# A change to a kernel

A Trainium2 kernel in raw Bass. Each change is traced through the code before it is run; then its result is given, and at the end why.

## The inputs

The reference program's inputs, by name, type and shape:

~~~text
L0_attn_x: float32 [2, 1024, 128]
L0_attn_norm_w: float32 [128]
L0_attn_Wq: float32 [128, 128]
L0_attn_Wk: float32 [128, 128]
L0_attn_Wv: float32 [128, 128]
L0_attn_Wqf: float32 [8, 16]
L0_attn_Wkf: float32 [8, 16]
L0_attn_Wout: float32 [256, 128]
L0_ffn_Wgate: float32 [128, 8]
L0_ffn_bgate: float32 [8]
L0_ffn_W1: float32 [8, 128, 256]
L0_ffn_b1: float32 [8, 256]
L0_ffn_W2: float32 [8, 128, 256]
L0_ffn_b2: float32 [8, 256]
L0_ffn_Wg: float32 [8, 256, 256]
L0_ffn_bg: float32 [8, 256]
L0_ffn_Wl: float32 [8, 256, 256]
L0_ffn_bl: float32 [8, 256]
L0_ffn_W3: float32 [8, 256, 128]
L0_ffn_b3: float32 [8, 128]
~~~

## The kernel

This version passes the check below. Parts that the changes do not touch are left out, as marked.

~~~python
from contextlib import ExitStack
import numpy as np
import concourse.bass as bass
from concourse import mybir
ALU = mybir.AluOpType
ACT = mybir.ActivationFunctionType
AX = mybir.AxisListType
F32 = mybir.dt.float32
BF16 = mybir.dt.bfloat16
B, T, D = 2, 1024, 128
H, HD = 16, 8
WINDOW = 64
CH = 128
NC = B * T // CH
GC = 4
NG = NC // GC
GT = GC * CH
UNITS = 4
UD = HD + 1
NF = UD * (UD + 1) // 2
FS = 48
PR = 2 * FS
NP = H // 2
SLOTS = [(0, 2), (1, 1), (2, 0), (0, 1), (1, 0), (0, 0)]
RUNS = [(0, 0, 0, 3), (3, 0, 1, 2), (5, 0, 2, 1)]
KP = HD * len(SLOTS)
ROW_VALID, ROW_ONE = KP + WINDOW, KP + WINDOW + 1
KR = KP + WINDOW + 2
BIG = -1.0e30
E, F = 8, 256
TOPK = 2
N = B * T
REGION = N + CH
ROW = D + 2 * E
NT = TOPK * N // CH + E
RESULTS = TOPK * N
EPS_LN, EPS_RMS, EPS_LIN = 1e-5, 1e-6, 1e-6
def constants():
# ... lines 39 to 41 left out
    sums = np.zeros((KR, 2, PR), np.float32)
# ... lines 43 to 56 left out
    keep = np.ones((128, NC + 1), np.float32)
# ... lines 58 to 70 left out
    c["iota8"] = np.tile(np.arange(E, dtype=np.float32), (128, 1))
    c["region0"] = np.tile(np.arange(E, dtype=np.float32) * REGION, (128, 1))
# ... lines 73 to 76 left out
    c["tiles"] = np.arange(NT, dtype=np.float32)[None]
# ... lines 78 to 85 left out
def build(nc, ins, con, out):
    with ExitStack() as ctx:
        sb = lambda n, s, d=F32: ctx.enter_context(nc.sbuf_tensor(n, s, d))
        sem = lambda n: ctx.enter_context(nc.semaphore(n))
        dram = lambda n, s, d=F32: nc.dram_tensor(n, s, d).ap()
        qa_parts = dram("qa_parts", (3, HD, 2, H, N), BF16)
# ... lines 92 to 94 left out
        ident = sb("ident", [128, 128])
        identb = sb("identb", [128, 128], BF16)
        sums = sb("sums", [KR, 2, PR], BF16)
        blockdiag = sb("blockdiag", [D, D])
        statemask = sb("statemask", [PR, 4 * UD])
        keep = sb("keep", [128, NC + 1])
        norm_w = sb("norm_w", [D, 1])
        wq = sb("wq", [D, D])
        wqT = sb("wqT", [D, D])
        wkv = sb("wkv", [D, 2, D])
        wout = sb("wout", [D, 2, D])
        wfeat = sb("wfeat", [16, 2, D])
        mblk = sb("mblk", [D, D])
        wa = sb("wa", [D, D])
        minus_half = sb("minus_half", [128, NC])
        x_all = sb("x_all", [CH, NC, D])
        stats = sb("stats", [CH, NC, 6])
        mv = sb("mv", [CH, NC, 2])
        vareps = sb("vareps", [CH, 2, NC])
        rstd = sb("rstd", [CH, NC])
        rboth = sb("rboth", [CH, NC])
        xscale = sb("xscale", [CH, NC])
        xbias = sb("xbias", [CH, NC])
        h_tok = sb("h_tok", [CH, GC, D])
        hT = sb("hT", [D, WINDOW + N])
        kv_tok = sb("kv_tok", [CH, NC, 3, D])
        rest = sb("rest", [D, 3, GT])
        w12_ = sb("w12", [D, E * 2 * F])
        wgl_ = sb("wgl", [128, E * 2 * 2 * F])
        qa = wgl_[:, 0:3 * N].bitcast(BF16).rearrange("p (a s t) -> p a s t", a=2, s=3)
# ... lines 125 to 128 left out
        u_tok = sb("u_tok", [CH, H, UD])
        usum = sb("usum", [CH, H])
        ut = sb("ut", [CH, H, UD])
        phik = sb("phik", [CH, 2, H, FS])
        v1 = sb("v1", [CH, 2, 2, H, 32])
        state = sb("state", [PR, H, 32])
# ... lines 135 to 151 left out
        wgate = sb("wgate", [D, E])
        bgate = sb("bgate", [128, E])
        iota8 = sb("iota8", [128, E])
        tokid = sb("tokid", [CH, NC])
        before = sb("before", [128, 128], BF16)
        ones = sb("ones", [128, 128], BF16)
        count = sb("count", [128, E])
        region0 = sb("region0", [128, E])
# ... lines 160 to 175 left out
        padrows = sb("padrows", [CH, ROW])
        tiles = sb("tiles", [1, NT])
# ... lines 178 to 185 left out
        w12 = w12_[:].rearrange("p (e f) -> p e f", e=E)
        wgl = wgl_[:].rearrange("p (e k f) -> p e k f", e=E, k=2)
        b12 = sb("b12", [128, E, 2 * F])
        b3 = sb("b3", [128, E, D])
# ... lines 190 to 205 left out
        res = [ks_[:].rearrange("p a w h t -> p (a w h t)").bitcast(F32)[:, 2048 * k:2048 * (k + 1)].rearrange("p (c d) -> p c d", c=NC) for k in range(2)]
        ps = ctx.enter_context(nc.psum_tensor("ps", [128, 8, 512], F32))
        SQ, ST, A, OUT0, OUT1, PHI, KV, TR = range(8)
        w_in, c_in, s_in = sem("w_in"), sem("c_in"), sem("s_in")
        x_in = [sem(f"x_in{g}") for g in range(NG)]
        zeroed = sem("zeroed")
        wstep, wstep_c = sem("wstep"), sem("wstep_c")
        mv_ready, ve_ready, pow_ready, rb_ready, h_ready = (sem(n) for n in ("mv_ready", "ve_ready", "pow_ready", "rb_ready", "h_ready"))
        hps_ready, hT_ready = sem("hps_ready"), sem("hT_ready")
        proj_ready, part0, rest1, part1, part2 = (sem(n) for n in ("proj_ready", "part0", "rest1", "part1", "part2"))
        kv_proj, kv_copied = sem("kv_proj"), sem("kv_copied")
        parts_out = [sem(f"parts_out{g}") for g in range(NG)]
        stack_in = [sem("stack_in0"), sem("stack_in1")]
        sq_ready, max_done, nh_done, mneg_ready = sem("sq_ready"), sem("max_done"), sem("nh_done"), sem("mneg_ready")
# ... lines 220 to 222 left out
        st_ready, exp_done, out_ready, evac_done = sem("st_ready"), sem("exp_done"), sem("out_ready"), sem("evac_done")
        t_lin, t_win, t_cat, cat_copied, wout_ready = (sem(n) for n in ("t_lin", "t_win", "t_cat", "cat_copied", "wout_ready"))
        z1, z2, norm_lin, norm_win = sem("z1"), sem("z2"), sem("norm_lin"), sem("norm_win")
        xaffine, xh_ready, x1_ready, st2_done, mv2_ready, ve2_ready, rstd2_ready, h2_ready = (
            sem(n) for n in ("xaffine", "xh_ready", "x1_ready", "st2_done", "mv2_ready", "ve2_ready", "rstd2_ready", "h2_ready"))
# ... lines 228 to 236 left out
        e_in, b_in = sem("e_in"), sem("b_in")
# ... lines 238 to 244 left out
        def settle(engine):
            engine.wait_ge(settled, 1)
        def computed(engine, value):
            if not isinstance(value, int):
                value = engine.snap(engine.to_reg(value))
            settle(engine)
            return value
# ... lines 252 to 254 left out
            def run(j, k, i, known, at):
                for d in places:
                    if at + d not in known and (not isinstance(j, int) or 0 <= j + d < NT):
                        known[at + d] = engine.value_load(table[0:1, 0, bass.ds(j + d, 1)], min_val=0, max_val=E - 1)
                step(j, k, turns(i, k), lambda d: known[at + d])
# ... lines 260 to 267 left out
            for j in range(NT - 4, NT + 2):
                run(j, j % 4, j // 4, known, j)
        x_dram = ins["x"].rearrange("b (c p) d -> p (b c) d", p=CH)
        N_W, N_C = 9, 16
        WRITES = 9
        STACKS = 16 * 3 * len(RUNS)
        split = lambda n: ins[n].rearrange("(a e) f -> a e f", a=1).to_broadcast([128, E, ins[n].shape[1]])
        def part_of(g, t, part):
            if t == 1:
                return kp[:, part, bass.ds(g * GT + WINDOW, GT)]
            return qa[:, t // 2, part, bass.ds(g * GT, GT)]
        def pad_regions(engine, experts):
            engine.wait_ge(tail_ready, 1)
            for e in experts:
                row = engine.value_load(tail_i[0:1, e:e + 1], min_val=0, max_val=E * REGION - CH)
                engine.dma_start(routed[bass.ds(row, CH), :], padrows[:]).then_inc(padded, 16)
        block = ctx.enter_context(nc.Block())
        @block.sync
        def _(sp):
            for g in range(NG):
                sp.dma_start(x_all[:, g * GC:(g + 1) * GC], x_dram[:, g * GC:(g + 1) * GC]).then_inc(x_in[g], 16)
            sp.wait_ge(w_in, 16 * N_W)
            for dst, name in ((identb, "identb"), (sums, "sums"), (statemask, "statemask"), (keep, "keep"), (iota8, "iota8"),
                              (region0, "region0"), (tokid, "tokid"), (before, "before"), (ones, "ones"), (padrows, "padrows"),
                              (tiles, "tiles"), (count, "region0")):
                sp.dma_start(dst[:].rearrange("r a f -> r (a f)") if name == "sums" else dst[:], con[name]).then_inc(c_in, 16)
            sp.dma_start(wout[:, 0, :], ins["Wout"][0:D, :]).then_inc(c_in, 16)
            sp.dma_start(wout[:, 1, :], ins["Wout"][D:2 * D, :]).then_inc(c_in, 16)
            sp.dma_start(wgate[:], ins["Wgate"]).then_inc(c_in, 16)
            sp.dma_start(bgate[:], ins["bgate"].rearrange("(a e) -> a e", a=1).to_broadcast([128, E])).then_inc(c_in, 16)
            for p in range(2):
                sp.dma_start(qs[KP:KR, p], con["qrows"]).then_inc(s_in, 16)
                sp.dma_start(as_[KP:KR, p], con["arows"]).then_inc(s_in, 16)
                for w in range(2):
                    sp.dma_start(ks[KP:KR, p, w], con["krows"]).then_inc(s_in, 16)
            sp.dma_start(b12[:, :, 0:F], split("b1")).then_inc(b_in, 16)
            sp.dma_start(b12[:, :, F:], split("b2")).then_inc(b_in, 16)
            sp.dma_start(b3[:], split("b3")).then_inc(b_in, 16)
            def write_parts(g):
                sp.wait_ge(part2, 3 * (g + 1))
                for p in range(3):
                    for t in range(2):
                        sp.dma_start(qa_parts[p, :, t, :, g * GT:(g + 1) * GT].rearrange("d h t -> h d t"),
                                     qa[:, t, p, g * GT:(g + 1) * GT]).then_inc(parts_out[g], 16)
                    lo = WINDOW + g * GT if g else 0
                    sp.dma_start(k_parts[2 - p, :, :, lo:WINDOW + (g + 1) * GT].rearrange("d h t -> h d t"),
                                 kp[:, p, lo:WINDOW + (g + 1) * GT]).then_inc(parts_out[g], 16)
            def load_stack(c, p, i):
                if not isinstance(c, int) or c >= 2:
                    sp.wait_ge(out_ready, UNITS * (2 * i + p - 1))
                for s, qp, kpp, n in RUNS:
                    rows = slice(HD * s, HD * (s + n))
                    sp.dma_start(qas[rows, p].rearrange("r a h t -> r (a h) t"),
                                 qa_parts[qp:qp + n, :, :, :, bass.ds(c * CH, CH)].rearrange("s d a h t -> (s d) (a h) t")).then_inc(stack_in[p], 16)
                    for w in range(2):
                        sp.dma_start(ks[rows, p, w],
                                     k_parts[kpp:kpp + n, :, :, bass.ds(c * CH + w * WINDOW, CH)].rearrange("s d h t -> (s d) h t")).then_inc(stack_in[p], 16)
                if p == 0:
                    sp.dma_start(ks[ROW_VALID:ROW_VALID + 1, p, 0], con["valid"][bass.ds(c, 1)]).then_inc(stack_in[p], 16)
            write_parts(0)
            sp.wait_ge(parts_out[0], 16 * WRITES)
            sp.wait_ge(s_in, 16 * 8)
            load_stack(0, 0, 0)
            load_stack(1, 1, 0)
            for g in range(1, NG):
                write_parts(g)
            for g in range(1, NG):
                sp.wait_ge(parts_out[g], 16 * WRITES)
            for c in range(2, 4):
                load_stack(c, c % 2, c // 2)
            with sp.Fori(2, NC // 2) as i:
                for p in range(2):
                    load_stack(i * 2 + p, p, i)
            sp.wait_ge(phik_ready, NC)
            sp.dma_start(bgl[:, :, 0:F], split("bg")).then_inc(b_in, 16)
            sp.dma_start(bgl[:, :, F:], split("bl")).then_inc(b_in, 16)
            for k in range(2):
                sp.dma_start(w3[:, :, k, :], ins["W3"][:, k * 128:(k + 1) * 128, :].rearrange("e d f -> d e f")).then_inc(b_in, 16)
            sp.dma_start(routed[E * REGION:E * REGION + CH, :], padrows[:]).then_inc(padded, 16)
            pad_regions(sp, range(0, E // 2))
            sp.wait_ge(table_ready, 1)
# ... lines 349 to 364 left out
            for g in range(NG):
                for k in range(2):
                    lo = k * N + g * GT
                    sp.dma_start(res[k][:, g * GC:(g + 1) * GC], results[lo:lo + GT, :].rearrange("(c p) d -> p c d", p=CH)).then_inc(res_in[g], 16)
            for g in range(NG):
                sp.wait_ge(out_sum, g + 1)
                sp.dma_start(out.rearrange("b (c p) d -> p (b c) d", p=CH)[:, g * GC:(g + 1) * GC], x_all[:, g * GC:(g + 1) * GC]).then_inc(done, 16)
            sp.wait_ge(done, 16 * NG)
        @block.tensor
        def _(pe):
            mm = nc.tensor.matmul
            pe.wait_ge(w_in, 16 * N_W)
            mm(ps[:, TR, 0:D], wfeat[:, 0, :], wfeat[:, 1, :], start=True, stop=True).then_inc(wstep, 1)
            pe.wait_ge(wstep_c, 1)
            mm(ps[:, A, 0:D], wqT[:], mblk[:], start=True, stop=True).then_inc(wstep, 1)
            def transposes(g):
                pe.wait_ge(h_ready, g + 1)
                if not isinstance(g, int) or g:
                    pe.wait_ge(hT_ready, g)
                for cc in range(GC):
                    t = nc.tensor.transpose(ps[:, TR, cc * CH:(cc + 1) * CH], h_tok[:, cc, :], ident[:])
                t.then_inc(hps_ready, 1)
            def group(g, last):
                pe.wait_ge(hT_ready, g + 1)
                pe.wait_ge(wstep_c, 2)
                for t, w in enumerate((wq[:], wkv[:, 0, :], wa[:])):
                    if not isinstance(g, int) or g:
                        pe.wait_ge(rest1, 3 * (g - 1) + t + 1)
                    mm(ps[:, SQ + t, :], w, hT[:, bass.ds(g * GT + WINDOW, GT)], start=True, stop=True).then_inc(proj_ready, 1)
                if not last:
                    transposes(g + 1)
                for cc in range(GC):
                    bank, lo = OUT0 + cc % 2, g * GT + cc * CH
                    if not isinstance(g, int) or g or cc > 1:
                        pe.wait_ge(kv_copied, GC * g + cc - 1)
                    mm(ps[:, bank, 0:2 * D], hT[:, lo + WINDOW:lo + WINDOW + CH], wkv[:].rearrange("p a d -> p (a d)"),
                       start=True, stop=True)
                    mm(ps[:, bank, 2 * D:3 * D], hT[:, lo:lo + CH], wkv[:, 1, :],
                       start=True, stop=True).then_inc(kv_proj, 1)
            transposes(0)
            for g in range(NG):
                group(g, g == NG - 1)
            pe.wait_ge(kv_copied, NC)
            pe.wait_ge(rest1, 3 * NG)
            pe.wait_ge(c_in, 16 * N_C)
            def post(c, u, p):
                static = isinstance(c, int)
                has = [not static or 0 <= c - k < NC for k in range(4)]
                if u == 0 and has[1]:
                    pe.wait_ge(evac_done, UNITS * c)
                    if not static or c > 1:
                        pe.wait_ge(x1_ready, c - 1)
# ... lines 417 to 598 left out
        @block.scalar
        def _(act):
            a_ = nc.scalar.activation
            for dst, src in ((wfeat[:, 0, :], ins["WqfT"]), (wfeat[:, 1, :], ins["WkfT"]), (blockdiag[:], con["blockdiag"]), (wqT[:], ins["WqT"]),
                             (ident[:], con["ident"]), (norm_w[:], ins["norm_w"].rearrange("(d a) -> d a", a=1)), (wq[:], ins["Wq"]),
                             (wkv[:, 0, :], ins["Wk"]), (wkv[:, 1, :], ins["Wv"])):
                act.dma_start(dst, src).then_inc(w_in, 16)
            act.wait_ge(w_in, 16 * N_W)
            act.wait_ge(wstep, 2)
            nc.scalar.mul(wa[:], ps[:, A, 0:D], 0.5).then_inc(wstep_c, 1)
            def normed(g):
                act.wait_ge(hps_ready, g + 1)
                a_(hT[:, bass.ds(g * GT + WINDOW, GT)], ps[:, TR, :], ACT.Copy, scale=norm_w[:, 0:1]).then_inc(hT_ready, 1)
            def group(g, last):
                for t in range(3):
                    act.wait_ge(proj_ready, 3 * g + t + 1)
                    a_(part_of(g, t, 0), ps[:, SQ + t, :], ACT.Copy, scale=float(HD) ** -0.5 if t == 0 else 1.0).then_inc(part0, 1)
                for t in range(3):
                    act.wait_ge(rest1, 3 * g + t + 1)
                    nc.scalar.copy(part_of(g, t, 1), rest[:, t, :]).then_inc(part1, 1)
                if not last:
                    normed(g + 1)
                for cc in range(GC):
                    act.wait_ge(kv_proj, g * GC + cc + 1)
                    nc.scalar.copy(kv_tok[:, bass.ds(g * GC + cc, 1)].rearrange("p a w d -> p (a w d)"),
                                   ps[:, OUT0 + cc % 2, 0:3 * D]).then_inc(kv_copied, 1)
            normed(0)
            group(0, False)
            with act.Fori(1, NG - 1) as g:
                group(g, False)
            group(NG - 1, True)
            def post(c, u):
                static = isinstance(c, int)
                has = [not static or 0 <= c - k < NC for k in range(4)]
                if u == 0 and has[3]:
                    act.wait_ge(r_gap, c - 2)
                    a_(egap[:], gap[:], ACT.Exp).then_inc(r_egap, 1)
                if u == 1 and has[1]:
                    if not static or c > 1:
                        act.wait_ge(x1_ready, c - 1)
                    a_(xh[:], x_all[:, bass.ds(c - 1, 1), :].rearrange("p a d -> p (a d)"), ACT.Identity,
                       scale=xscale[:, bass.ds(c - 1, 1)], bias=xbias[:, bass.ds(c - 1, 1)]).then_inc(xh_ready, 1)
                if u == 2 and (has[1] or has[2]):
                    lo, hi = (0 if has[1] else 2), (3 if has[2] else 2)
                    act.wait_ge(t_cat, c)
                    nc.scalar.copy(catT[:, lo:hi].rearrange("p k t -> p (k t)"), ps[:, TR, lo * CH:hi * CH]).then_inc(cat_copied, 1)
# ... lines 645 to 651 left out
            def chunk(c, p):
                for u in range(UNITS):
                    n = c * UNITS + u
                    early = isinstance(n, int)
                    j, hf = u // 2, u % 2
                    bank = OUT0 + u % 2
                    if not (early and c == 0):
                        post(c, u)
                    act.wait_ge(st_ready, n + 1)
                    a_(pmat[:, u % 2].rearrange("p g t -> p (g t)"), ps[:, ST, :], ACT.Exp).then_inc(exp_done, 1)
                    if not early or c < NC - 1 or u < 3:
                        squares(n + 1, (u + 1) % 4)
                    act.wait_ge(out_ready, n + 1)
                    if u == 0 and (not early or n > 4):
                        act.wait_ge(t_win, c - 1)
                    nc.scalar.copy(linT[:, p, u, :], ps[:, bank, 0:CH])
                    nc.scalar.copy(winT[:, p, 2 * hf:2 * hf + 2, j * WINDOW:(j + 1) * WINDOW],
                                   ps[:, bank, CH:2 * CH].rearrange("p (s t) -> p s t", s=2)).then_inc(evac_done, 1)
            act.wait_ge(xaffine, 1)
            squares(0, 0)
            weights = [(w12[:, :, 0:F], ins["W1"]), (w12[:, :, F:], ins["W2"])] + [
                (wgl[:, :, k, lo:lo + F], ins[n][:, k * 128:(k + 1) * 128, :]) for k in range(2) for lo, n in ((0, "Wg"), (F, "Wl"))]
            def weights_in(some):
                for dst, src in some:
                    act.dma_start(dst, src.rearrange("e d f -> d e f")).then_inc(e_in, 16)
            for c in range(4):
                chunk(c, c % 2)
                if c == 0:
                    for g in range(NG):
                        act.wait_ge(parts_out[g], 16 * WRITES)
                weights_in(weights[c:c + 1])
            with act.Fori(2, NC // 2 - 1) as i:
                for p in range(2):
                    chunk(i * 2 + p, p)
            for c in range(NC - 2, NC):
                chunk(c, c % 2)
                weights_in(weights[4 + c - (NC - 2):][:1])
            for c in range(NC, NC + 3):
                for u in range(UNITS):
                    post(c, u)
# ... lines 692 to 721 left out
        def _(dve):
            v = nc.vector
            v.memset(hT[:, 0:WINDOW], 0.0).then_inc(settled, 1)
            for c in range(NC):
                if c % GC == 0:
                    dve.wait_ge(x_in[c // GC], 16)
                v.bn_stats(stats[:, c, :], x_all[:, c, :]).then_inc(mv_ready, 1)
            for c in range(NC):
                if c % GC == 0:
                    dve.wait_ge(mv_ready, NC)
                v.bn_aggr(mv[:, c, :], stats[:, c, :]).then_inc(mv_ready, 1)
            dve.wait_ge(mv_ready, 2 * NC)
            var = mv[:, :, 1]
            v.tensor_scalar(vareps[:, 0, :], var, EPS_LN, None, ALU.add).then_inc(ve_ready, 1)
            dve.wait_ge(pow_ready, 1)
            v.tensor_tensor(rboth[:], rstd[:], rstd[:], ALU.mult).then_inc(rb_ready, 1)
            v.scalar_tensor_tensor(out=xbias[:], in0=mv[:, :, 0], scalar=-1.0, in1=rstd[:], op0=ALU.mult, op1=ALU.mult)
            v.tensor_scalar(xscale[:], rstd[:], 1.0, None, ALU.add).then_inc(xaffine, 1)
            dve.wait_ge(rb_ready, 1)
            v.tensor_tensor(rboth[:], rboth[:], var, ALU.mult).then_inc(rb_ready, 1)
            dve.wait_ge(rb_ready, 2)
            v.tensor_scalar(vareps[:, 1, :], rboth[:], EPS_RMS, None, ALU.add).then_inc(ve_ready, 1)
            dve.wait_ge(w_in, 16 * N_W)
            dve.wait_ge(wstep, 1)
            v.tensor_tensor(mblk[:], ps[:, TR, 0:D], blockdiag[:], ALU.mult).then_inc(wstep_c, 1)
            dve.wait_ge(pow_ready, 2)
            v.tensor_tensor(rboth[:], vareps[:, 1, :], rstd[:], ALU.mult).then_inc(rb_ready, 1)
            dve.wait_ge(rb_ready, 3)
            def key_features(c, p):
                static = isinstance(c, int)
                if not static or c > 1:
                    dve.wait_ge(out_ready, UNITS * (c - 1))
                    dve.wait_ge(phik_ready, c)
                if not static or c:
                    dve.wait_ge(cross_ready, c)
                if static and c < 2:
                    dve.wait_ge(kv_copied, NC if c else GC)
                v.tensor_copy(v1[:, p, 1, :, 0:HD], kv_tok[:, bass.ds(c, 1), 1, :].rearrange("p a (h d) -> p (a h) d", h=H))
                v.tensor_copy(v1[:, p, 0, :, 0:HD], kv_tok[:, bass.ds(c, 1), 2, :].rearrange("p a (h d) -> p (a h) d", h=H))
                v.tensor_copy(u_tok[:, :, 1:UD], kv_tok[:, bass.ds(c, 1), 0, :].rearrange("p a (h d) -> p (a h) d", h=H)).then_inc(us, 1)
                dve.wait_ge(us, c * 2 + 1)
                v.tensor_reduce(usum[:], u_tok[:], AX.X, ALU.add).then_inc(us, 1)
                dve.wait_ge(us, c * 2 + 2)
                v.scalar_tensor_tensor(out=ut[:], in0=u_tok[:], scalar=2.0, in1=usum[:].to_broadcast([CH, H, UD]),
                                       op0=ALU.mult, op1=ALU.subtract).then_inc(ut_done, 1)
                dve.wait_ge(ut_done, c + 1)
                v.tensor_tensor(phik[:, p, :, 0:UD], ut[:], u_tok[:], ALU.mult).then_inc(phik_ready, 1)
            def rows(g):
                if not isinstance(g, int) or g:
                    dve.wait_ge(hps_ready, g)
                for cc in range(GC):
                    at = bass.ds(g * GC + cc, 1)
                    t = v.tensor_scalar(h_tok[:, cc, :], x_all[:, at, :].rearrange("p a d -> p (a d)"),
                                        mv[:, at, 0:1].rearrange("p a d -> p (a d)"), rboth[:, at], ALU.subtract, ALU.mult)
                t.then_inc(h_ready, 1)
            def group(g, last):
                if not last:
                    rows(g + 1)
                for t in range(3):
                    dve.wait_ge(part0, 3 * g + t + 1)
                    if t == 0 and (not isinstance(g, int) or g):
                        dve.wait_ge(part2, 3 * g)
                    v.scalar_tensor_tensor(out=rest[:, t, :], in0=ps[:, SQ + t, :], scalar=float(HD) ** -0.5 if t == 0 else 1.0,
                                           in1=part_of(g, t, 0), op0=ALU.mult, op1=ALU.subtract).then_inc(rest1, 1)
                for t in range(3):
                    dve.wait_ge(part1, 3 * g + t + 1)
                    v.tensor_tensor(part_of(g, t, 2), rest[:, t, :], part_of(g, t, 1), ALU.subtract).then_inc(part2, 1)
            rows(0)
            dve.wait_ge(zeroed, 7)
            group(0, False)
            key_features(0, 0)
            with dve.Fori(1, NG - 1) as g:
                group(g, False)
            group(NG - 1, True)
            dve.wait_ge(c_in, 16 * N_C)
            def post(c, u, p, i):
                static = isinstance(c, int)
                has = [not static or 0 <= c - k < NC for k in range(4)]
                tr = ps[:, TR, :].rearrange("p (h f) -> p h f", f=32)
                z3 = zrec[:].rearrange("p (h a) -> p h a", a=1)
                if u == 0:
                    n = c - 2
                    if has[3]:
                        dve.wait_ge(r_egap, n)
                        v.tensor_scalar(wsum[:], egap[:], 1.0, None, ALU.add).then_inc(r_ws, 1)
                    if has[1]:
                        dve.wait_ge(t_lin, c)
                        v.tensor_scalar(z3, tr[:, :, HD:UD], EPS_LIN, None, ALU.add).then_inc(z1, 1)
                    if has[3]:
                        dve.wait_ge(r_ws, n)
# ... lines 812 to 1025 left out
            for g in range(NG):
                at = slice(g * GC, (g + 1) * GC)
                dve.wait_ge(res_in[g], 32)
                v.tensor_tensor(res[0][:, at], res[0][:, at], res[1][:, at], ALU.add).then_inc(res_sum, 1)
                dve.wait_ge(res_sum, g + 1)
                v.tensor_tensor(x_all[:, at], x_all[:, at], res[0][:, at], ALU.add).then_inc(out_sum, 1)
        @block.gpsimd
        def _(pool):
            q = nc.gpsimd
            q.memset(minus_half[:], -0.5).then_inc(zeroed, 1)
            q.memset(v1[:], 0.0).then_inc(zeroed, 1)
            q.memset(kp[:, :, 0:WINDOW], 0.0).then_inc(zeroed, 1)
            q.memset(state[:], 0.0).then_inc(zeroed, 1)
            q.memset(phik[:], 0.0).then_inc(zeroed, 1)
            q.memset(u_tok[:, :, 0:1], 1.0).then_inc(zeroed, 1)
            pool.wait_ge(zeroed, 6)
            q.memset(v1[:, :, :, :, HD:HD + 1], 1.0).then_inc(zeroed, 1)
            for k in range(2):
                pool.wait_ge(ve_ready, k + 1)
                q.tensor_tensor(rstd[:] if k == 0 else vareps[:, 1, :], vareps[:, k, :], minus_half[:], ALU.pow).then_inc(pow_ready, 1)
            def cross_products(c, p, part):
                if part == 0:
                    pool.wait_ge(us, computed(pool, c * 2 + 1))
                at = UD
                for dl in range(1, UD):
# ... lines 1051 to 1058 left out
            def post(c, u, p, i):
                static = isinstance(c, int)
                has = [not static or 0 <= c - k < NC for k in range(4)]
                if u == 1 and has[3]:
                    if not static or c > 4:
                        pool.wait_ge(scattered[1 - p], computed(pool, 32 * (i - 2 + p)))
                    pool.wait_ge(h2_ready, computed(pool, c - 2))
                    q.tensor_copy(routed_row[:, 1 - p, 0:D], h2[:, 1 - p, :]).then_inc(staged, 1)
                if u == 3 and has[1]:
                    pool.wait_ge(ve2_ready, computed(pool, c))
                    q.tensor_tensor(rstd2[:], ve2[:], minus_half[:, 0:1], ALU.pow).then_inc(rstd2_ready, 1)
                if u == 3 and has[3]:
                    pool.wait_ge(r_slot, computed(pool, c - 2))
                    pool.wait_ge(r_row, computed(pool, c - 2))
                    pool.wait_ge(staged, computed(pool, c - 2))
                    scatter(1 - p, 0)
                    if static and c == NC + 2:
                        scatter(1 - p, 1)
                if u == 0 and (not static or 0 <= c - 4 < NC - 1):
                    scatter(p, 1)
            def chunk(c, p, i):
                first = isinstance(c, int) and c == 0
                for u in range(UNITS):
                    n = c * UNITS + u
                    pool.wait_ge(square_done, computed(pool, n + 1))
                    q.affine_select(out=amat[:, u % 2], in_=amat[:, u % 2], compare_op=ALU.is_ge, fill=0.0, base=0,
                                    pattern=[[0, 4], [1, CH]], channel_multiplier=-1).then_inc(amask_ready, 1)
                    if u >= 2 and not (isinstance(c, int) and c == NC - 1):
                        cross_products(c + 1, 1 - p, u - 2)
                    if not first:
                        post(c, u, p, i)
# ... lines 1090 to 1108 left out
_NAMES = {"x": "L0_attn_x", "norm_w": "L0_attn_norm_w", "Wq": "L0_attn_Wq", "Wk": "L0_attn_Wk", "Wv": "L0_attn_Wv", "Wout": "L0_attn_Wout",
          **{n: "L0_ffn_" + n for n in ("Wgate", "bgate", "W1", "b1", "W2", "b2", "Wg", "bg", "Wl", "bl", "W3", "b3")}}
def kernel(**inputs):
# ... lines 1112 to 1115 left out
    arrays["WqfT"] = np.ascontiguousarray(np.tile(np.transpose(inputs["L0_attn_Wqf"]), (1, H)))
    arrays["WkfT"] = np.ascontiguousarray(np.tile(np.transpose(inputs["L0_attn_Wkf"]), (1, H)))
    con = constants()
    nc = _bacc.Bacc("TRN2", target_bir_lowering=False, num_devices=1)
    feed, ins, cin = {}, {}, {}
    for group, aps, pre in ((arrays, ins, "in_"), (con, cin, "const_")):
        for k, a in group.items():
            feed[pre + k] = a
            aps[k] = nc.dram_tensor(pre + k, a.shape, mybir.dt.from_np(a.dtype), kind="ExternalInput").ap()
    out = nc.dram_tensor("out", (B, T, D), F32, kind="ExternalOutput").ap()
# ... lines 1126 to 1129 left out
~~~

## The check

Each version is built for the chip and then run in the instruction-level simulator with its race detector on. The run must end, and the outputs must be finite and agree with the reference within bounds. A version can fail by a data race, a semaphore race, a deadlock, NaN or inf, wrong values, a read of memory that it has not written, or a refusal by the build. The simulator fills memory that was never written with NaN and refuses most reads of bytes that still belong to an earlier tile.

## Change 1, to the kernel above

~~~diff
--- before.py
+++ after.py
@@ -206,14 +206,14 @@
         res = [ks_[:].rearrange("p a w h t -> p (a w h t)").bitcast(F32)[:, 2048 * k:2048 * (k + 1)].rearrange("p (c d) -> p c d", c=NC) for k in range(2)]
         ps = ctx.enter_context(nc.psum_tensor("ps", [128, 8, 512], F32))
         SQ, ST, A, OUT0, OUT1, PHI, KV, TR = range(8)
-        w_in, c_in, s_in = sem("w_in"), sem("c_in"), sem("s_in")
+        i_in, n_in, w_in, f_in, c_in, r_in, s_in = (sem(n) for n in ("i_in", "n_in", "w_in", "f_in", "c_in", "r_in", "s_in"))
         x_in = [sem(f"x_in{g}") for g in range(NG)]
         zeroed = sem("zeroed")
         wstep, wstep_c = sem("wstep"), sem("wstep_c")
         mv_ready, ve_ready, pow_ready, rb_ready, h_ready = (sem(n) for n in ("mv_ready", "ve_ready", "pow_ready", "rb_ready", "h_ready"))
         hps_ready, hT_ready = sem("hps_ready"), sem("hT_ready")
         proj_ready, part0, rest1, part1, part2 = (sem(n) for n in ("proj_ready", "part0", "rest1", "part1", "part2"))
-        kv_proj, kv_copied = sem("kv_proj"), sem("kv_copied")
+        kv_proj, kv_even, kv_odd = sem("kv_proj"), sem("kv_even"), sem("kv_odd")
         parts_out = [sem(f"parts_out{g}") for g in range(NG)]
         stack_in = [sem("stack_in0"), sem("stack_in1")]
         sq_ready, max_done, nh_done, mneg_ready = sem("sq_ready"), sem("max_done"), sem("nh_done"), sem("mneg_ready")
@@ -268,8 +268,8 @@
             for j in range(NT - 4, NT + 2):
                 run(j, j % 4, j // 4, known, j)
         x_dram = ins["x"].rearrange("b (c p) d -> p (b c) d", p=CH)
-        N_W, N_C = 9, 16
-        WRITES = 9
+        N_W, N_F, N_C, N_R = 3, 4, 4, 12
+        WRITES = 6
         STACKS = 16 * 3 * len(RUNS)
         split = lambda n: ins[n].rearrange("(a e) f -> a e f", a=1).to_broadcast([128, E, ins[n].shape[1]])
         def part_of(g, t, part):
@@ -286,35 +286,35 @@
         def _(sp):
             for g in range(NG):
                 sp.dma_start(x_all[:, g * GC:(g + 1) * GC], x_dram[:, g * GC:(g + 1) * GC]).then_inc(x_in[g], 16)
-            sp.wait_ge(w_in, 16 * N_W)
-            for dst, name in ((identb, "identb"), (sums, "sums"), (statemask, "statemask"), (keep, "keep"), (iota8, "iota8"),
-                              (region0, "region0"), (tokid, "tokid"), (before, "before"), (ones, "ones"), (padrows, "padrows"),
-                              (tiles, "tiles"), (count, "region0")):
-                sp.dma_start(dst[:].rearrange("r a f -> r (a f)") if name == "sums" else dst[:], con[name]).then_inc(c_in, 16)
-            sp.dma_start(wout[:, 0, :], ins["Wout"][0:D, :]).then_inc(c_in, 16)
-            sp.dma_start(wout[:, 1, :], ins["Wout"][D:2 * D, :]).then_inc(c_in, 16)
-            sp.dma_start(wgate[:], ins["Wgate"]).then_inc(c_in, 16)
-            sp.dma_start(bgate[:], ins["bgate"].rearrange("(a e) -> a e", a=1).to_broadcast([128, E])).then_inc(c_in, 16)
+            for dst, src in ((wfeat[:, 0, :], ins["WqfT"]), (wfeat[:, 1, :], ins["WkfT"]), (blockdiag[:], con["blockdiag"]), (wqT[:], ins["WqT"])):
+                sp.dma_start(dst, src).then_inc(f_in, 16)
             for p in range(2):
                 sp.dma_start(qs[KP:KR, p], con["qrows"]).then_inc(s_in, 16)
                 sp.dma_start(as_[KP:KR, p], con["arows"]).then_inc(s_in, 16)
                 for w in range(2):
                     sp.dma_start(ks[KP:KR, p, w], con["krows"]).then_inc(s_in, 16)
-            sp.dma_start(b12[:, :, 0:F], split("b1")).then_inc(b_in, 16)
-            sp.dma_start(b12[:, :, F:], split("b2")).then_inc(b_in, 16)
-            sp.dma_start(b3[:], split("b3")).then_inc(b_in, 16)
+            for dst, name in ((identb, "identb"), (sums, "sums"), (statemask, "statemask"), (keep, "keep")):
+                sp.dma_start(dst[:].rearrange("r a f -> r (a f)") if name == "sums" else dst[:], con[name]).then_inc(c_in, 16)
+            def router_in():
+                for dst, name in ((iota8, "iota8"), (region0, "region0"), (tokid, "tokid"), (before, "before"), (ones, "ones"),
+                                  (padrows, "padrows"), (tiles, "tiles"), (count, "region0")):
+                    sp.dma_start(dst[:], con[name]).then_inc(r_in, 16)
+                sp.dma_start(wout[:, 0, :], ins["Wout"][0:D, :]).then_inc(r_in, 16)
+                sp.dma_start(wout[:, 1, :], ins["Wout"][D:2 * D, :]).then_inc(r_in, 16)
+                sp.dma_start(wgate[:], ins["Wgate"]).then_inc(r_in, 16)
+                sp.dma_start(bgate[:], ins["bgate"].rearrange("(a e) -> a e", a=1).to_broadcast([128, E])).then_inc(r_in, 16)
             def write_parts(g):
                 sp.wait_ge(part2, 3 * (g + 1))
                 for p in range(3):
-                    for t in range(2):
-                        sp.dma_start(qa_parts[p, :, t, :, g * GT:(g + 1) * GT].rearrange("d h t -> h d t"),
-                                     qa[:, t, p, g * GT:(g + 1) * GT]).then_inc(parts_out[g], 16)
+                    sp.dma_start(qa_parts[p, :, :, :, g * GT:(g + 1) * GT].rearrange("d a h t -> h d a t"),
+                                 qa[:, :, p, g * GT:(g + 1) * GT]).then_inc(parts_out[g], 16)
                     lo = WINDOW + g * GT if g else 0
                     sp.dma_start(k_parts[2 - p, :, :, lo:WINDOW + (g + 1) * GT].rearrange("d h t -> h d t"),
                                  kp[:, p, lo:WINDOW + (g + 1) * GT]).then_inc(parts_out[g], 16)
-            def load_stack(c, p, i):
-                if not isinstance(c, int) or c >= 2:
-                    sp.wait_ge(out_ready, UNITS * (2 * i + p - 1))
+            def load_stack(c):
+                p = c % 2
+                if c >= 2:
+                    sp.wait_ge(out_ready, UNITS * (c - 1))
                 for s, qp, kpp, n in RUNS:
                     rows = slice(HD * s, HD * (s + n))
                     sp.dma_start(qas[rows, p].rearrange("r a h t -> r (a h) t"),
@@ -327,17 +327,22 @@
             write_parts(0)
             sp.wait_ge(parts_out[0], 16 * WRITES)
             sp.wait_ge(s_in, 16 * 8)
-            load_stack(0, 0, 0)
-            load_stack(1, 1, 0)
-            for g in range(1, NG):
+            load_stack(0)
+            write_parts(1)
+            load_stack(1)
+            router_in()
+            for g in range(2, NG):
                 write_parts(g)
             for g in range(1, NG):
                 sp.wait_ge(parts_out[g], 16 * WRITES)
-            for c in range(2, 4):
-                load_stack(c, c % 2, c // 2)
-            with sp.Fori(2, NC // 2) as i:
-                for p in range(2):
-                    load_stack(i * 2 + p, p, i)
+            pieces = [(w12[:, :, 0:F], ins["W1"].rearrange("e d f -> d e f"), e_in), (w12[:, :, F:], ins["W2"].rearrange("e d f -> d e f"), e_in)] + [
+                (wgl[:, :, k, lo:lo + F], ins[n][:, k * 128:(k + 1) * 128, :].rearrange("e d f -> d e f"), e_in)
+                for k in range(2) for lo, n in ((0, "Wg"), (F, "Wl"))] + [
+                (b12[:, :, 0:F], split("b1"), b_in), (b12[:, :, F:], split("b2"), b_in), (b3[:], split("b3"), b_in)]
+            for c in range(2, NC):
+                load_stack(c)
+                for dst, src, got in pieces[c - 3:c - 2] if c >= 3 else ():
+                    sp.dma_start(dst, src).then_inc(got, 16)
             sp.wait_ge(phik_ready, NC)
             sp.dma_start(bgl[:, :, 0:F], split("bg")).then_inc(b_in, 16)
             sp.dma_start(bgl[:, :, F:], split("bl")).then_inc(b_in, 16)
@@ -373,10 +378,11 @@
         @block.tensor
         def _(pe):
             mm = nc.tensor.matmul
-            pe.wait_ge(w_in, 16 * N_W)
-            mm(ps[:, TR, 0:D], wfeat[:, 0, :], wfeat[:, 1, :], start=True, stop=True).then_inc(wstep, 1)
-            pe.wait_ge(wstep_c, 1)
-            mm(ps[:, A, 0:D], wqT[:], mblk[:], start=True, stop=True).then_inc(wstep, 1)
+            def weights_folded():
+                pe.wait_ge(f_in, 16 * N_F)
+                mm(ps[:, KV, 0:D], wfeat[:, 0, :], wfeat[:, 1, :], start=True, stop=True).then_inc(wstep, 1)
+                pe.wait_ge(wstep_c, 1)
+                mm(ps[:, PHI, 0:D], wqT[:], mblk[:], start=True, stop=True).then_inc(wstep, 1)
             def transposes(g):
                 pe.wait_ge(h_ready, g + 1)
                 if not isinstance(g, int) or g:
@@ -386,29 +392,37 @@
                 t.then_inc(hps_ready, 1)
             def group(g, last):
                 pe.wait_ge(hT_ready, g + 1)
-                pe.wait_ge(wstep_c, 2)
+                if not g:
+                    pe.wait_ge(w_in, 16 * N_W)
                 for t, w in enumerate((wq[:], wkv[:, 0, :], wa[:])):
                     if not isinstance(g, int) or g:
                         pe.wait_ge(rest1, 3 * (g - 1) + t + 1)
+                    if not g and t == 2:
+                        weights_folded()
+                        pe.wait_ge(wstep_c, 2)
                     mm(ps[:, SQ + t, :], w, hT[:, bass.ds(g * GT + WINDOW, GT)], start=True, stop=True).then_inc(proj_ready, 1)
                 if not last:
                     transposes(g + 1)
                 for cc in range(GC):
                     bank, lo = OUT0 + cc % 2, g * GT + cc * CH
                     if not isinstance(g, int) or g or cc > 1:
-                        pe.wait_ge(kv_copied, GC * g + cc - 1)
+                        pe.wait_ge((kv_even, kv_odd)[cc % 2], (GC * g + cc) // 2)
                     mm(ps[:, bank, 0:2 * D], hT[:, lo + WINDOW:lo + WINDOW + CH], wkv[:].rearrange("p a d -> p (a d)"),
                        start=True, stop=True)
                     mm(ps[:, bank, 2 * D:3 * D], hT[:, lo:lo + CH], wkv[:, 1, :],
                        start=True, stop=True).then_inc(kv_proj, 1)
+            pe.wait_ge(i_in, 16)
             transposes(0)
             for g in range(NG):
                 group(g, g == NG - 1)
-            pe.wait_ge(kv_copied, NC)
+            pe.wait_ge(kv_even, NC // 2)
+            pe.wait_ge(kv_odd, NC // 2)
             pe.wait_ge(rest1, 3 * NG)
             pe.wait_ge(c_in, 16 * N_C)
             def post(c, u, p):
                 static = isinstance(c, int)
+                if static and c == 1 and u == 0:
+                    pe.wait_ge(r_in, 16 * N_R)
                 has = [not static or 0 <= c - k < NC for k in range(4)]
                 if u == 0 and has[1]:
                     pe.wait_ge(evac_done, UNITS * c)
@@ -599,18 +613,19 @@
         @block.scalar
         def _(act):
             a_ = nc.scalar.activation
-            for dst, src in ((wfeat[:, 0, :], ins["WqfT"]), (wfeat[:, 1, :], ins["WkfT"]), (blockdiag[:], con["blockdiag"]), (wqT[:], ins["WqT"]),
-                             (ident[:], con["ident"]), (norm_w[:], ins["norm_w"].rearrange("(d a) -> d a", a=1)), (wq[:], ins["Wq"]),
-                             (wkv[:, 0, :], ins["Wk"]), (wkv[:, 1, :], ins["Wv"])):
+            act.dma_start(ident[:], con["ident"]).then_inc(i_in, 16)
+            act.dma_start(norm_w[:], ins["norm_w"].rearrange("(d a) -> d a", a=1)).then_inc(n_in, 16)
+            for dst, src in ((wq[:], ins["Wq"]), (wkv[:, 0, :], ins["Wk"]), (wkv[:, 1, :], ins["Wv"])):
                 act.dma_start(dst, src).then_inc(w_in, 16)
-            act.wait_ge(w_in, 16 * N_W)
-            act.wait_ge(wstep, 2)
-            nc.scalar.mul(wa[:], ps[:, A, 0:D], 0.5).then_inc(wstep_c, 1)
+            act.wait_ge(n_in, 16)
             def normed(g):
                 act.wait_ge(hps_ready, g + 1)
                 a_(hT[:, bass.ds(g * GT + WINDOW, GT)], ps[:, TR, :], ACT.Copy, scale=norm_w[:, 0:1]).then_inc(hT_ready, 1)
             def group(g, last):
                 for t in range(3):
+                    if not g and t == 2:
+                        act.wait_ge(wstep, 2)
+                        nc.scalar.mul(wa[:], ps[:, PHI, 0:D], 0.5).then_inc(wstep_c, 1)
                     act.wait_ge(proj_ready, 3 * g + t + 1)
                     a_(part_of(g, t, 0), ps[:, SQ + t, :], ACT.Copy, scale=float(HD) ** -0.5 if t == 0 else 1.0).then_inc(part0, 1)
                 for t in range(3):
@@ -618,15 +633,12 @@
                     nc.scalar.copy(part_of(g, t, 1), rest[:, t, :]).then_inc(part1, 1)
                 if not last:
                     normed(g + 1)
-                for cc in range(GC):
+                for cc in range(0, GC, 2):
                     act.wait_ge(kv_proj, g * GC + cc + 1)
-                    nc.scalar.copy(kv_tok[:, bass.ds(g * GC + cc, 1)].rearrange("p a w d -> p (a w d)"),
-                                   ps[:, OUT0 + cc % 2, 0:3 * D]).then_inc(kv_copied, 1)
+                    nc.scalar.copy(kv_tok[:, g * GC + cc].rearrange("p w d -> p (w d)"), ps[:, OUT0, 0:3 * D]).then_inc(kv_even, 1)
             normed(0)
-            group(0, False)
-            with act.Fori(1, NG - 1) as g:
-                group(g, False)
-            group(NG - 1, True)
+            for g in range(NG):
+                group(g, g == NG - 1)
             def post(c, u):
                 static = isinstance(c, int)
                 has = [not static or 0 <= c - k < NC for k in range(4)]
@@ -669,23 +681,13 @@
                                    ps[:, bank, CH:2 * CH].rearrange("p (s t) -> p s t", s=2)).then_inc(evac_done, 1)
             act.wait_ge(xaffine, 1)
             squares(0, 0)
-            weights = [(w12[:, :, 0:F], ins["W1"]), (w12[:, :, F:], ins["W2"])] + [
-                (wgl[:, :, k, lo:lo + F], ins[n][:, k * 128:(k + 1) * 128, :]) for k in range(2) for lo, n in ((0, "Wg"), (F, "Wl"))]
-            def weights_in(some):
-                for dst, src in some:
-                    act.dma_start(dst, src.rearrange("e d f -> d e f")).then_inc(e_in, 16)
             for c in range(4):
                 chunk(c, c % 2)
-                if c == 0:
-                    for g in range(NG):
-                        act.wait_ge(parts_out[g], 16 * WRITES)
-                weights_in(weights[c:c + 1])
             with act.Fori(2, NC // 2 - 1) as i:
                 for p in range(2):
                     chunk(i * 2 + p, p)
             for c in range(NC - 2, NC):
                 chunk(c, c % 2)
-                weights_in(weights[4 + c - (NC - 2):][:1])
             for c in range(NC, NC + 3):
                 for u in range(UNITS):
                     post(c, u)
@@ -722,31 +724,27 @@
         def _(dve):
             v = nc.vector
             v.memset(hT[:, 0:WINDOW], 0.0).then_inc(settled, 1)
-            for c in range(NC):
-                if c % GC == 0:
-                    dve.wait_ge(x_in[c // GC], 16)
-                v.bn_stats(stats[:, c, :], x_all[:, c, :]).then_inc(mv_ready, 1)
-            for c in range(NC):
-                if c % GC == 0:
-                    dve.wait_ge(mv_ready, NC)
-                v.bn_aggr(mv[:, c, :], stats[:, c, :]).then_inc(mv_ready, 1)
-            dve.wait_ge(mv_ready, 2 * NC)
             var = mv[:, :, 1]
-            v.tensor_scalar(vareps[:, 0, :], var, EPS_LN, None, ALU.add).then_inc(ve_ready, 1)
-            dve.wait_ge(pow_ready, 1)
-            v.tensor_tensor(rboth[:], rstd[:], rstd[:], ALU.mult).then_inc(rb_ready, 1)
-            v.scalar_tensor_tensor(out=xbias[:], in0=mv[:, :, 0], scalar=-1.0, in1=rstd[:], op0=ALU.mult, op1=ALU.mult)
-            v.tensor_scalar(xscale[:], rstd[:], 1.0, None, ALU.add).then_inc(xaffine, 1)
-            dve.wait_ge(rb_ready, 1)
-            v.tensor_tensor(rboth[:], rboth[:], var, ALU.mult).then_inc(rb_ready, 1)
-            dve.wait_ge(rb_ready, 2)
-            v.tensor_scalar(vareps[:, 1, :], rboth[:], EPS_RMS, None, ALU.add).then_inc(ve_ready, 1)
-            dve.wait_ge(w_in, 16 * N_W)
-            dve.wait_ge(wstep, 1)
-            v.tensor_tensor(mblk[:], ps[:, TR, 0:D], blockdiag[:], ALU.mult).then_inc(wstep_c, 1)
-            dve.wait_ge(pow_ready, 2)
-            v.tensor_tensor(rboth[:], vareps[:, 1, :], rstd[:], ALU.mult).then_inc(rb_ready, 1)
-            dve.wait_ge(rb_ready, 3)
+            def statistics(g):
+                at = slice(g * GC, (g + 1) * GC)
+                dve.wait_ge(x_in[g], 16)
+                for c in range(g * GC, (g + 1) * GC):
+                    t = v.bn_stats(stats[:, c, :], x_all[:, c, :])
+                t.then_inc(mv_ready, 1)
+                dve.wait_ge(mv_ready, 2 * g + 1)
+                for c in range(g * GC, (g + 1) * GC):
+                    t = v.bn_aggr(mv[:, c, :], stats[:, c, :])
+                t.then_inc(mv_ready, 1)
+                dve.wait_ge(mv_ready, 2 * g + 2)
+                v.tensor_scalar(vareps[:, 1, at], var[:, at], 1.0 + EPS_RMS, EPS_RMS * EPS_LN, ALU.mult, ALU.add).then_inc(ve_ready, 1)
+            def residual_affine():
+                dve.wait_ge(pow_ready, NG + 1)
+                v.scalar_tensor_tensor(out=xbias[:], in0=mv[:, :, 0], scalar=-1.0, in1=rstd[:], op0=ALU.mult, op1=ALU.mult)
+                v.tensor_scalar(xscale[:], rstd[:], 1.0, None, ALU.add).then_inc(xaffine, 1)
+            def weights_masked():
+                dve.wait_ge(f_in, 16 * N_F)
+                dve.wait_ge(wstep, 1)
+                v.tensor_tensor(mblk[:], ps[:, KV, 0:D], blockdiag[:], ALU.mult).then_inc(wstep_c, 1)
             def key_features(c, p):
                 static = isinstance(c, int)
                 if not static or c > 1:
@@ -755,7 +753,8 @@
                 if not static or c:
                     dve.wait_ge(cross_ready, c)
                 if static and c < 2:
-                    dve.wait_ge(kv_copied, NC if c else GC)
+                    dve.wait_ge(kv_even, (NC if c else GC) // 2)
+                    dve.wait_ge(kv_odd, (NC if c else GC) // 2)
                 v.tensor_copy(v1[:, p, 1, :, 0:HD], kv_tok[:, bass.ds(c, 1), 1, :].rearrange("p a (h d) -> p (a h) d", h=H))
                 v.tensor_copy(v1[:, p, 0, :, 0:HD], kv_tok[:, bass.ds(c, 1), 2, :].rearrange("p a (h d) -> p (a h) d", h=H))
                 v.tensor_copy(u_tok[:, :, 1:UD], kv_tok[:, bass.ds(c, 1), 0, :].rearrange("p a (h d) -> p (a h) d", h=H)).then_inc(us, 1)
@@ -767,35 +766,44 @@
                 dve.wait_ge(ut_done, c + 1)
                 v.tensor_tensor(phik[:, p, :, 0:UD], ut[:], u_tok[:], ALU.mult).then_inc(phik_ready, 1)
             def rows(g):
-                if not isinstance(g, int) or g:
+                dve.wait_ge(pow_ready, g + 1)
+                if g:
                     dve.wait_ge(hps_ready, g)
                 for cc in range(GC):
-                    at = bass.ds(g * GC + cc, 1)
-                    t = v.tensor_scalar(h_tok[:, cc, :], x_all[:, at, :].rearrange("p a d -> p (a d)"),
-                                        mv[:, at, 0:1].rearrange("p a d -> p (a d)"), rboth[:, at], ALU.subtract, ALU.mult)
+                    at = g * GC + cc
+                    t = v.tensor_scalar(h_tok[:, cc, :], x_all[:, at, :], mv[:, at, 0:1], rboth[:, at:at + 1], ALU.subtract, ALU.mult)
                 t.then_inc(h_ready, 1)
             def group(g, last):
                 if not last:
                     rows(g + 1)
                 for t in range(3):
+                    if not g and t == 1:
+                        weights_masked()
                     dve.wait_ge(part0, 3 * g + t + 1)
-                    if t == 0 and (not isinstance(g, int) or g):
+                    if t == 0 and g:
                         dve.wait_ge(part2, 3 * g)
                     v.scalar_tensor_tensor(out=rest[:, t, :], in0=ps[:, SQ + t, :], scalar=float(HD) ** -0.5 if t == 0 else 1.0,
                                            in1=part_of(g, t, 0), op0=ALU.mult, op1=ALU.subtract).then_inc(rest1, 1)
-                for t in range(3):
-                    dve.wait_ge(part1, 3 * g + t + 1)
-                    v.tensor_tensor(part_of(g, t, 2), rest[:, t, :], part_of(g, t, 1), ALU.subtract).then_inc(part2, 1)
+                dve.wait_ge(part1, 3 * g + 1)
+                v.tensor_tensor(part_of(g, 0, 2), rest[:, 0, :], part_of(g, 0, 1), ALU.subtract).then_inc(part2, 1)
+                for cc in range(1, GC, 2):
+                    dve.wait_ge(kv_proj, g * GC + cc + 1)
+                    v.tensor_copy(kv_tok[:, g * GC + cc].rearrange("p w d -> p (w d)"), ps[:, OUT1, 0:3 * D]).then_inc(kv_odd, 1)
+            statistics(0)
             rows(0)
+            for g in range(1, NG):
+                statistics(g)
             dve.wait_ge(zeroed, 7)
             group(0, False)
             key_features(0, 0)
-            with dve.Fori(1, NG - 1) as g:
-                group(g, False)
-            group(NG - 1, True)
+            for g in range(1, NG):
+                group(g, g == NG - 1)
+            residual_affine()
             dve.wait_ge(c_in, 16 * N_C)
             def post(c, u, p, i):
                 static = isinstance(c, int)
+                if static and c == 1 and u == 0:
+                    dve.wait_ge(r_in, 16 * N_R)
                 has = [not static or 0 <= c - k < NC for k in range(4)]
                 tr = ps[:, TR, :].rearrange("p (h f) -> p h f", f=32)
                 z3 = zrec[:].rearrange("p (h a) -> p h a", a=1)
@@ -1035,14 +1043,24 @@
             q.memset(minus_half[:], -0.5).then_inc(zeroed, 1)
             q.memset(v1[:], 0.0).then_inc(zeroed, 1)
             q.memset(kp[:, :, 0:WINDOW], 0.0).then_inc(zeroed, 1)
-            q.memset(state[:], 0.0).then_inc(zeroed, 1)
-            q.memset(phik[:], 0.0).then_inc(zeroed, 1)
-            q.memset(u_tok[:, :, 0:1], 1.0).then_inc(zeroed, 1)
-            pool.wait_ge(zeroed, 6)
+            pool.wait_ge(zeroed, 3)
             q.memset(v1[:, :, :, :, HD:HD + 1], 1.0).then_inc(zeroed, 1)
-            for k in range(2):
-                pool.wait_ge(ve_ready, k + 1)
-                q.tensor_tensor(rstd[:] if k == 0 else vareps[:, 1, :], vareps[:, k, :], minus_half[:], ALU.pow).then_inc(pow_ready, 1)
+            for g in range(NG):
+                at = slice(g * GC, (g + 1) * GC)
+                pool.wait_ge(ve_ready, g + 1)
+                q.tensor_tensor(rboth[:, at], vareps[:, 1, at], minus_half[:, at], ALU.pow).then_inc(pow_ready, 1)
+                if g == 0:
+                    q.memset(state[:], 0.0).then_inc(zeroed, 1)
+                    q.memset(phik[:], 0.0).then_inc(zeroed, 1)
+                    q.memset(u_tok[:, :, 0:1], 1.0).then_inc(zeroed, 1)
+            for g in range(NG):
+                for t in range(1, 3):
+                    pool.wait_ge(part1, 3 * g + t + 1)
+                    q.tensor_tensor(part_of(g, t, 2), rest[:, t, :], part_of(g, t, 1), ALU.subtract).then_inc(part2, 1)
+                if g == 0:
+                    q.tensor_scalar(vareps[:, 0, :], mv[:, :, 1], EPS_LN, None, ALU.add).then_inc(rb_ready, 1)
+                    pool.wait_ge(rb_ready, 1)
+                    q.tensor_tensor(rstd[:], vareps[:, 0, :], minus_half[:], ALU.pow).then_inc(pow_ready, 1)
             def cross_products(c, p, part):
                 if part == 0:
                     pool.wait_ge(us, computed(pool, c * 2 + 1))
~~~

### Trace

1. Hunks in order.
 - Semaphores: `w_in, c_in, s_in` gain `i_in, n_in, f_in, r_in`; `kv_copied` becomes `kv_even` and `kv_odd`.
 - Constants: `N_W, N_F, N_C, N_R = 3, 4, 4, 12`; `WRITES = 6`.
 - SP: feature weights under `f_in`; router constants in `router_in()`; `b12`/`b3` moved late; `qa_parts` written by one DMA over both t; `load_stack(c)` unrolled, with expert weights between stacks.
 - PE: folding goes to banks KV and PHI, inside group 0; kv waits are split; `r_in` is waited in `post(1, 0)`.
 - ACT: fewer DMAs, `wa` at t == 2, even kv copies only, static groups, weight DMAs removed.
 - DVE: statistics per group, closed-form variance, odd kv copies, part 2 only for t == 0, `residual_affine`, split kv waits.
 - Pool: `rboth` per group, memsets moved, part 2 for t = 1, 2, `rstd` after group 0.

2. DMA counts. `f_in` has 4. `w_in` has wq and two wkv, 3. `c_in` has identb, sums, statemask, keep, 4. `r_in` has 8 + 4 = 12. `s_in` has 2·(2+2) = 8. `parts_out[g]` has 3·(1+1) = 6. `e_in` has 2+4 = 6, and `b_in` has 3+4 = 7, as before.

3. Does `pieces[c - 3:c - 2]` issue them all? For c = 3 it is piece 0; c = 8 gives piece 5, the last of `e_in`; c = 11 gives piece 8, the last. For c = 12 to 15 the slice is empty. All nine go out once.

4. Can the weights overwrite `qa`, which shares `wgl_`? The ACT wait on `parts_out` is gone. SP itself waits `parts_out[0]` and then `for g in range(1, NG)` before the loop over c, so every DMA read of `qa` and `kp` is complete. `write_parts` waited `part2`, after the compute readers. The aliases in lines 125 to 128 are left out; waiting for all parts covers `kp` as well.

5. The new DMA: destination `"d a h t -> h d a t"` is [16, 8, 2, 512] with steps N, 2·H·N, H·N, 1. The source `qa[:, :, p, ...]` is [128, 2, 512]. Element order: partition h·8+d, then a, then t, the same on both sides, so the values are right. The destination has four dimensions (h step 2048, d step 65536, a step 32768, so (d a) would merge only if d stepped 2·32768 = 65536). That equality holds: d steps 65536 = 2·32768, so d and a do merge in DRAM to 16 items of step 32768. The SBUF side, however, has d on partitions and a on the free axis, so the pair stays split there. As written, the sides are p a t against h d a t. Every other printed DMA has three dimensions or fewer on each side. The Trainium skill does not give a dimension limit for a plain DMA; its operand layout for compute engines is 4-D. This remains an open build risk, not a finding. The source partition is in dim 0 only, as the skill's DMA rules ask.

6. Statistics. DVE: last `bn_stats` of group g gives `mv_ready` 2g+1, last `bn_aggr` 2g+2, both waited. g = 0: 1, 2; g = 3: 7, 8. Only this engine increments, and its queue is strict FIFO. The old value is rstd·(rstd²·var+1e-6)^-½ = (var + 1e-6·(var+1e-5))^-½, which is `1.0 + EPS_RMS` times var plus `EPS_RMS * EPS_LN`. Equal.

7. Pool start. `pool.wait_ge(zeroed, 3)` covers `minus_half`, `v1`, `kp`. Then the ones in `v1` make 4; after the first pow three more make 7. DVE waits for 7 after `statistics(3)`; Pool needs only `ve_ready` 1 for them. `rows(0)` waits `pow_ready` 1, which follows `ve_ready` 1. No cycle. Pool reads `mv` for `rstd` after `ve_ready` 4, and its own `vareps[:, 0, :]` after `rb_ready` 1. `pow_ready` is then 5, which is `NG + 1`, waited by `residual_affine` before `xaffine`.

8. Group 0 by hand. PE waits `i_in`, transposes (`h_ready` 1), `hps_ready` 1. ACT has `n_in`, writes hT, `hT_ready` 1. PE waits `w_in`, issues t = 0 and 1. DVE `rows(1)` has `pow_ready` 2 and `hps_ready` 1. ACT gives `part0` 1, 2 and waits `wstep` 2. DVE does rest t = 0, then `weights_masked` waits `wstep` 1. PE at t = 2 writes KV, `wstep` 1; DVE gives `wstep_c` 1; PE writes PHI, `wstep` 2; ACT writes `wa`, `wstep_c` 2; PE runs t = 2. Each wait has a producer not behind it. Both banks have been read before PE continues.

9. kv banks. g = 0: cc 0, 1 free; cc 2 waits `kv_even` 1; cc 3 waits `kv_odd` 1. g = 1: 2, 2, 3, 3. g = 3: 6, 6, 7, 7. Each value is exactly the previous copies from that bank. DVE waits `kv_proj` 4g+2 and 4g+4; ACT 4g+1 and 4g+3. DVE reaches the first after `part1` 3g+1, which ACT gives before `normed`. PE's `transposes(g+1)` needs `h_ready` g+2, given at the head of the same DVE group, so the chain moves. `kv_tok[:, g * GC + cc]` is [128, 3, 128], 384 columns, as the bank slice. OUT0 goes only to ACT and OUT1 only to DVE.

10. `part2` now has two incrementing engines. Can 3(g+1) be met early? Pool's increments of group g+1 need `part1` of g+1, which needs `rest1` of g+1, which DVE issues after `dve.wait_ge(part2, 3 * g)` with the new g, that is after all three of group g. So the first three increments are always group 0's. The same wait protects `rest` from overwrite while Pool reads. Pool operands are `rest`, `kp`, `qa`, all SBUF.

11. `key_features(0, 0)`: both kv semaphores at 2; for c = 1 both at 8. `phik`, `u_tok`, `v1` are behind `zeroed` 7. Pool finishes all four groups before cross products, and DVE needs `cross_ready` only for c ≥ 1, after its groups.

12. Moved constants. `ident` is waited under `i_in` by PE, `norm_w` under `n_in` by ACT, `blockdiag` under `f_in` by DVE. Router data: PE and DVE wait `r_in` at static c = 1, u = 0. `padrows` is read by SP after `phik_ready` 16, which DVE reaches in a chunk after its `post(1, 0)`. The chunk callers are left out, as are any unprinted uses of `ones` or `wout` in chunk 0.

13. Stacks. `UNITS * (c - 1)` equals the old `UNITS * (2 * i + p - 1)`. `load_stack(1)` reads k columns to 128+64+128 = 320, below group 0's end at 576; c = 3 ends at 576 but follows all `parts_out`. `router_in` has no wait, so SP cannot block there.

14. Weighing. No printed order or count breaks. The two-engine `part2` is the riskiest new synchronisation and is closed by `dve.wait_ge(part2, 3 * g)`. What remains is whether the build takes the four-dimension `qa_parts` write, and the unprinted readers of router constants. The forecast is a pass, with a build refusal as the main alternative.

Verdict before the run: it passes the check (chance of passing: 73 in 100).

### Result

The version passed the check. It also gave the right result on a Trainium2 chip.

## Why change 1 passed

A near version failed with a semaphore race:

~~~text
SemaphoreRace: PE (I-570) waits for semaphore $100 i_in >= 16, which can be met by Activation (I-4214) (incremented it to 16) and also by Activation (I-4215) (incremented it to 32): on hardware the wait may pass after either.
~~~

From that version to this one:

~~~diff
--- before.py
+++ after.py
@@ -207,5 +207,5 @@
         ps = ctx.enter_context(nc.psum_tensor("ps", [128, 8, 512], F32))
         SQ, ST, A, OUT0, OUT1, PHI, KV, TR = range(8)
-        i_in, w_in, f_in, c_in, r_in, s_in = (sem(n) for n in ("i_in", "w_in", "f_in", "c_in", "r_in", "s_in"))
+        i_in, n_in, w_in, f_in, c_in, r_in, s_in = (sem(n) for n in ("i_in", "n_in", "w_in", "f_in", "c_in", "r_in", "s_in"))
         x_in = [sem(f"x_in{g}") for g in range(NG)]
         zeroed = sem("zeroed")
@@ -615,8 +615,8 @@
             a_ = nc.scalar.activation
             act.dma_start(ident[:], con["ident"]).then_inc(i_in, 16)
-            act.dma_start(norm_w[:], ins["norm_w"].rearrange("(d a) -> d a", a=1)).then_inc(i_in, 16)
+            act.dma_start(norm_w[:], ins["norm_w"].rearrange("(d a) -> d a", a=1)).then_inc(n_in, 16)
             for dst, src in ((wq[:], ins["Wq"]), (wkv[:, 0, :], ins["Wk"]), (wkv[:, 1, :], ins["Wv"])):
                 act.dma_start(dst, src).then_inc(w_in, 16)
-            act.wait_ge(i_in, 32)
+            act.wait_ge(n_in, 16)
             def normed(g):
                 act.wait_ge(hps_ready, g + 1)
~~~

Change 1 splits one startup wait, `act.wait_ge(w_in, 16 * N_W)` with nine loads, into several. PE now starts after `pe.wait_ge(i_in, 16)`, which must mean that `ident` has landed.

In this version `i_in` has one incrementing DMA, the load of `ident`, and the load of `norm_w` increments `n_in`. Each wait of 16 is that semaphore's full total.

In the near version both loads incremented `i_in`. ACT waited for 32, the full total, but PE waited for 16. The message names both increments from Activation, to 16 and to 32, and says that the wait may pass after either. Issue order does not help. The Trainium skill's DMA page says that completion is not FIFO per issuing engine, and that a shared semaphore's count can be filled by another DMA's early increments. Eight of `ident`'s engines and eight increments of `norm_w` would do. PE could then transpose with part of `ident` missing. No run of the near version on a chip is shown.

The rule comes from the message and that page: a partial count over DMAs in flight together identifies none of them.

The `part2` counter, now fed by DVE and Pool, stays sound because `dve.wait_ge(part2, 3 * g)` separates the groups.

The trace in hindsight. The forecast was right. Steps 8 to 10 carried it: the start order, the per-bank kv counts and the `part2` separation hold on recount. 

The trace missed the place where the near version broke. Step 2 totals `f_in`, `w_in`, `c_in`, `r_in` and `s_in` but not `i_in` and `n_in`. Step 12 only says `ident` is "waited under `i_in` by PE", without asking which other DMA could supply the 16.

The result settles step 5's doubt about the four-dimension `qa_parts` write: the build takes it and the values are right on the chip. Step 12's ordering of the router constants in SP and the early chunks rested on left-out callers; the run found no fault there.

To carry over. When a change splits a load wait so that one engine starts earlier, list every DMA that increments each new semaphore and check that each wait asks for the whole total of the DMAs that may be in flight, not a part chosen by issue order.
